# A change to a kernel

A Trainium2 kernel in raw Bass. Each change is traced through the code before it is run; then its result is given, and at the end why.

## The inputs

From the reference program:

~~~python
kernel_name = 'mk_xattn_ffn_d1_seqx_r8_4cc2b4'
~~~

The reference program's inputs, by name, type and shape:

~~~text
x: float32 [64, 128, 128]
ctx_1024: float32 [64, 77, 128]
L0_xattn_W_ih: float32 [512, 256]
L0_xattn_W_hh: float32 [512, 128]
L0_xattn_b_ih: float32 [512]
L0_xattn_b_hh: float32 [512]
L0_xattn_Wq: float32 [128, 128]
L0_xattn_Wout: float32 [128, 256]
L0_xattn_b_out: float32 [128]
L0_ffn_gate_w: float32 [8, 128]
L0_ffn_gate_b: float32 [8]
L0_ffn_expert_w: float32 [8, 128, 128]
L0_ffn_expert_b: float32 [8, 128]
~~~

## The kernel

This version passes the check below. Parts that the changes do not touch are left out, as marked.

~~~python
from contextlib import ExitStack
import numpy as np
import concourse.bass as bass
from concourse import mybir
ALU = mybir.AluOpType
ACT = mybir.ActivationFunctionType
AX_X = mybir.AxisListType.X
F32 = mybir.dt.float32
BF16 = mybir.dt.bfloat16
B, T, D, S, E = 64, 128, 128, 77, 8
H = D
EPS = 1e-5
G = 2
NB = B // G
NC = NB // 2
J = 4
R = NB // J
NP = R // 2
PAIRS = B // 2
SA = 64
SB = S - SA
PC = 2 * S
TC = 2 * SB
PAD = (R - 2) * NC
U = 2
STEPS2 = T // U
TURNS = T * G
BIG = 1e30
FG = 4
FTILES = B // FG
FV = FG - 1
C_ID = 0
C_SEL = C_ID + 128
C_SEL2 = C_SEL + NB
C_FOLD = C_SEL2 + NB
C_MASK = C_FOLD + B
C_OWN = C_MASK + 2
C_BIG = C_OWN + 2 * NB
C_ONE = C_BIG + PC
C_ALL = C_ONE + NB
SLOT = (1, 2, 3, 0)
WEIGHT_FACTORS = (0.5, 0.5, 1.0, 0.5, 0.5, 0.5, 1.0, 0.5, 0.25, 0.25, 0.5, 0.25)
def constants():
    c = np.zeros((128, C_ALL), np.float32)
    c[:, C_ID:C_ID + 128] = np.eye(128)
    for pair in range(NC):
        for half in range(2):
            row = 32 * (pair // NP) + 2 * (pair % NP) + half
            c[row, C_SEL + half * NC + pair] = 1
            c[row, C_SEL2 + 2 * pair + half] = 1
    for r in range(128):
        c[r, C_FOLD + r % B] = 1.0 / T
    c[32:, C_MASK + 0] = -1
    c[64:, C_MASK + 1] = -1
    c[:, C_OWN:C_OWN + NB] = 1
    for i in range(NP):
        for j in range(J):
            first = C_OWN + NB + R * j + 2 * i
            c[32 * i:32 * i + TC, first:first + 2] = 1
    for col in range(PC):
        half = col // SA if col < 2 * SA else (col - 2 * SA) // SB
        for j in range(J):
            c[32 * j + 1 - half:32 * j + R:2, C_BIG + col] = BIG
    c[[0, 32, 64], C_ONE:C_ONE + NB] = 1
    return c
def xattn_moe(nc, x_tbd, ctx_dup, w_gates, b_ih, b_hh, w_q, w_out, b_out,
              gate_w, gate_b, expert_w, expert_b, consts, out):
    x_tb = x_tbd.rearrange("t b d -> (t b) d")
    with ExitStack() as ctx:
        def sb(name, shape, dt):
            return ctx.enter_context(nc.sbuf_tensor(name, shape, dt))
        def sem(name):
            return ctx.enter_context(nc.semaphore(name))
        cst = sb("cst", [128, C_ALL], F32)
        ident = cst[:, C_ID:C_ID + 128]
        sel = cst[:, C_SEL:C_SEL + NB]
        sel2 = cst[:, C_SEL2:C_SEL2 + NB]
        fold = cst[:, C_FOLD:C_FOLD + B]
        big = cst[:, C_BIG:C_BIG + PC]
        own = cst[:, C_OWN:C_OWN + 2 * NB]
        def mask(n):
            return cst[:, C_MASK + n:C_MASK + n + 1]
# ... lines 83 to 91 left out
        wg = sb("wg", [128, 3, J, 4, 32], F32)
        wh = sb("wh", [128, 128], F32)
# ... lines 94 to 96 left out
        bh = sb("bh", [128, 4, 128], F32)
        bhi = sb("bhi", [128, 4, 128], BF16)
        b3 = sb("b3", [128, J, 4, 32], BF16)
        ones = sb("ones", [128, NB], BF16)
        onesf = sb("onesf", [B, 128], F32)
        bo = sb("bo", [128, 1], F32)
        ew = sb("ew", [128, E, 128], F32)
        eb = sb("eb", [128, E], F32)
        gw = sb("gw", [128, E], F32)
        gb = sb("gb", [B, E], F32)
# ... lines 107 to 111 left out
        hT = [sb(f"hT{g}", [128, PAD + NB], F32) for g in range(G)]
# ... lines 113 to 120 left out
        xb = sb("xb", [128, D], F32)
# ... lines 122 to 129 left out
        mhalf = sb("mhalf", [128, 1], F32)
        xn = sb("xn", [128, D], F32)
        xT = [sb(f"xT{n}", [128, U * B], F32) for n in range(2)]
        y = sb("y", [128, D], F32)
        z = sb("z", [128, D], F32)
        zsum = sb("zsum", [128, D], F32)
        pooled = sb("pooled", [128, B], F32)
        lg = sb("lg", [B, E], F32)
# ... lines 138 to 151 left out
        res = sb("res", [128, 2, FG, D], F32)
        bank = [ctx.enter_context(nc.psum_tensor(f"bank{n}", [128, 512], F32)) for n in range(8)]
        ps_gates = [bank[g][:, 0:128] for g in range(G)]
        ps_atT = [bank[g][:, 128:128 + NB] for g in range(G)]
        ps_row = [bank[2 + g][:, 0:PC] for g in range(G)]
        ps_a = [bank[2 + g][:, 256:256 + 2 * NB] for g in range(G)]
        ps_val = [bank[4 + g][:, 0:128] for g in range(G)]
        ps_xT = bank[6][:, 0:128]
        ps_zT = bank[6][:, 128:256]
        ps_y = bank[7][:, 0:128]
        s_kw = sem("kv_weights_loaded")
        s_bw = sem("biases_loaded")
        s_w = sem("weights_loaded")
        s_ctx = [sem(f"context_loaded{n}") for n in range(4)]
        s_ew = sem("expert_weights_loaded")
        s_ms = sem("memsets_done")
        s_pm = sem("pool_memsets_done")
        s_ws = sem("weights_scaled")
        s_b = sem("bias_chain")
        s_ct2 = sem("context_tails_packed")
        s_kp = sem("key_products")
        s_kc = sem("keys_copied")
        s_vp = sem("value_products")
        s_vc = sem("values_copied")
        s_gates = sem("gates_ready")
        s_tg = sem("gates_tanh")
# ... lines 178 to 194 left out
        s_x1 = sem("ln1_stats")
        s_x2 = sem("ln1_mean_var")
        s_xv = sem("ln1_var_eps")
        s_xs = sem("ln1_rstd")
        s_xn = sem("ln1_ready")
        s_xT = sem("ln1_transposed")
        s_xc = sem("ln1_copied")
        s_xb = sem("xb_loaded")
        s_yT = sem("attn_pair_transposed")
        s_y = sem("y_ready")
        s_y1 = sem("ln2_stats")
# ... lines 206 to 211 left out
        s_zc = sem("z_stored")
        s_gt = sem("gating_tensor")
        s_gv = sem("gating_vector")
# ... lines 215 to 228 left out
        def pair_of(columns, c, i):
            first = PAD + c - 2 * i * NC
            return columns[:, first:first + (2 * i + 1) * NC + 1:NC]
        def pairs_of(g, c, n, first, count):
            return ctxT[:, g * NB:(g + 1) * NB, first:first + count]\
                .rearrange("p (f c) s -> p c f s", f=2)[:, c:c + n, :, :]
        @block.sync
        def _(sp):
            sp.dma_start(wo[:, :], w_out).then_inc(s_kw, 16)
            sp.dma_start(wq[:, :], w_q).then_inc(s_kw, 16)
            sp.dma_start(cst[:, :], consts).then_inc(s_kw, 16)
            for n in range(4):
                part = slice(n * B // 4, (n + 1) * B // 4)
                sp.dma_start(ctxT[:, part, :], ctx_dup[:, part, :]).then_inc(s_ctx[n], 16)
            sp.dma_start(xb[:, :], x_tb[0:128, :]).then_inc(s_xb, 16)
            sp.dma_start(ew[:, :, :], expert_w).then_inc(s_ew, 16)
            sp.dma_start(eb[:, :], expert_b).then_inc(s_ew, 16)
            sp.dma_start(gw[:, :], gate_w).then_inc(s_ew, 16)
            sp.dma_start(gb[:, :], gate_b).then_inc(s_ew, 16)
            def load_xa(n):
                sp.wait_ge(s_xn, n)
                sp.dma_start(xa[:, :], x_tb[n * 128:(n + 1) * 128, :]).then_inc(s_xa, 16)
            load_xa(1)
            load_xa(2)
            for n in range(STEPS2):
                if n >= 1:
                    sp.wait_ge(s_y, n)
                    sp.dma_start(xb[:, :], x_tb[n * 128:(n + 1) * 128, :]).then_inc(s_xb, 16)
                if n + 3 < STEPS2:
                    load_xa(n + 3)
            def load_x(tile):
                sp.dma_start(xo[:, tile % 2, :, :], x_tbd[:, tile * FG:(tile + 1) * FG, :])\
                    .then_inc(s_xo[tile % 2], 16)
            for tile in range(2):
                load_x(tile)
            for tile in range(FTILES):
                sp.wait_ge(s_fr, tile + 1)
                sp.dma_start(out[:, tile * FG:(tile + 1) * FG, :], res[:, tile % 2, :, :])\
                    .then_inc(s_out[tile % 2], 16)
                sp.wait_ge(s_out[tile % 2], 16 * (tile // 2 + 1))
                if tile + 2 < FTILES:
                    load_x(tile + 2)
        @block.gpsimd
        def _(pool):
            pool.memset(mhalf[:, :], -0.5).then_inc(s_pm, 1)
            pool.memset(zsum[:, :], 0.0).then_inc(s_zs, 1)
            pool.wait_ge(s_pm, 1)
            def pack_tails(g):
                for n in range(2):
                    pool.wait_ge(s_ctx[2 * g + n], 16)
                pool.tensor_copy(ctx_tails[:, g * NC:(g + 1) * NC, :, :], pairs_of(g, 0, NC, SA, SB)).then_inc(s_ct2, 1)
            def rstd1(n):
                pool.wait_ge(s_x2, n + 1)
                pool.tensor_scalar(ve1[:, :], mv1[:, 1:2], EPS, None, ALU.add).then_inc(s_xv, 1)
                pool.wait_ge(s_xv, n + 1)
                pool.tensor_tensor(rs1[:, :], ve1[:, :], mhalf[:, :], ALU.pow).then_inc(s_xs, 1)
            def rstd2(n):
                pool.wait_ge(s_y2, n + 1)
                pool.tensor_scalar(ve2[:, :], mv2[:, 1:2], EPS, None, ALU.add).then_inc(s_yv, 1)
                pool.wait_ge(s_yv, n + 1)
                pool.tensor_tensor(rs2[:, :], ve2[:, :], mhalf[:, :], ALU.pow).then_inc(s_ys, 1)
            def add_z(n):
                pool.wait_ge(s_z, n + 1)
                pool.wait_ge(s_zs, n + 1)
                pool.tensor_tensor(zsum[:, :], zsum[:, :], z[:, :], ALU.add).then_inc(s_zs, 1)
            rstd1(0)
            for g in range(G):
                pack_tails(g)
            rstd1(1)
            for n in range(STEPS2):
                if n + 2 < STEPS2:
                    rstd1(n + 2)
                if n >= 2:
                    add_z(n - 2)
                if n >= 1:
                    rstd2(n - 1)
            add_z(STEPS2 - 2)
            rstd2(STEPS2 - 1)
            add_z(STEPS2 - 1)
            pool.wait_ge(s_gv, 5)
            for n in range(FTILES):
                for e in range(E):
# ... lines 311 to 328 left out
        def _(act):
            act.dma_start(xa[:, :], x_tb[0:128, :]).then_inc(s_xa, 16)
            act.dma_start(bi[:, :, :], b_ih).then_inc(s_bw, 16)
            act.dma_start(bh[:, :, :], b_hh).then_inc(s_bw, 16)
            act.dma_start(bo[:, :], b_out).then_inc(s_bw, 16)
            act.dma_start(wf[:, :, :], w_gates).then_inc(s_w, 16)
            def copy_xT(n):
                act.wait_ge(s_xT, n + 1)
                act.copy(xT[n % 2][:, :], ps_xT).then_inc(s_xc, 1)
            def store_z(n):
                act.wait_ge(s_zT, n + 1)
                act.copy(zT[:, :, n * U:(n + 1) * U].rearrange("p b u -> p u b"),
                         ps_zT.rearrange("p (u b) -> p u b", u=U)).then_inc(s_zc, 1)
            copy_xT(0)
            for n in range(10):
                act.wait_ge(s_kp, n + 1)
                if n < 8:
                    to, part = keys[:, 4 * n:4 * n + 4, 0:2 * SA], bank[n % 2][:, :]
                    part = part.rearrange("p (q c) -> p q c", q=4)
                else:
                    to = keys[:, 16 * (n - 8):16 * (n - 7), 2 * SA:]
                    part = bank[n % 2][:, 0:NC * TC].rearrange("p (q c) -> p q c", q=16)
                act.activation(to, part, ACT.Copy, scale=-0.5).then_inc(s_kc, 1)
            def exps(k, g):
                act.wait_ge(s_mx, k + 1)
                act.activation(expo[g][:, :], masked[g][:, :], ACT.Exp, bias=neg_max[g][:, 0:1], scale=-1.0).then_inc(s_ex, 1)
            def gates_tanh(k, g):
                act.wait_ge(s_gates, k + 1)
                act.activation(tg[g][:, 0:4, :].rearrange("p m h -> p (m h)"), ps_gates[g], ACT.Tanh)\
                    .then_inc(s_tg, 1)
            def c_tanh(k, g):
                act.wait_ge(s_c, k + 1)
                act.activation(tc[g][:, :], c2[g], ACT.Tanh, scale=0.5).then_inc(s_tc, 1)
            def scale_values(t):
                act.wait_ge(s_vl, 2 * t + 1)
                act.wait_ge(s_rd, 2 * t + 1)
                act.activation(vs[0][:, :], ps_val[0], ACT.Copy, scale=rden[0][:, 0:1]).then_inc(s_vs[0], 1)
            def attn(k, t, g):
                act.wait_ge(s_aT, k + 1)
                act.activation(attn_all[:, t, g * NB:(g + 1) * NB], ps_atT[g], ACT.Tanh, bias=bo[:, 0:1])\
                    .then_inc(s_at, 1)
            act.wait_ge(s_bw, 48)
            for t in range(T):
                gates_tanh(2 * t, 0)
                if t >= 1:
                    attn(2 * t - 1, t - 1, 1)
                c_tanh(2 * t, 0)
                gates_tanh(2 * t + 1, 1)
                c_tanh(2 * t + 1, 1)
                if t % 2 == 0 and t // 2 + 1 < STEPS2:
                    copy_xT(t // 2 + 1)
                if t % 2 == 1 and t >= 5:
                    store_z(t // 2 - 2)
                exps(2 * t, 0)
                exps(2 * t + 1, 1)
                scale_values(t)
                attn(2 * t, t, 0)
            attn(TURNS - 1, T - 1, 1)
            store_z(STEPS2 - 2)
            store_z(STEPS2 - 1)
            act.wait_ge(s_gv, 3)
            act.activation(ge[:, :], lg[:, :], ACT.Exp, bias=ntop[:, 0:1]).then_inc(s_ga, 1)
            for n in range(FTILES):
                for e in range(E):
                    k = n * E + e
                    act.wait_ge(s_fp, k + 1)
                    for_vector, for_pool = bank[k % 4][:, 0:FV * T], bank[k % 4][:, FV * T:]
                    if k >= 4:
                        act.wait_ge(s_fm, k - 3)
                    act.activation(gl[:, k % 4, :], for_pool, ACT.Gelu, bias=eb[:, e:e + 1]).then_inc(s_fh, 1)
                    act.activation(for_vector, for_vector, ACT.Gelu, bias=eb[:, e:e + 1]).then_inc(s_fg, 1)
        @block.vector
        def _(dve):
            dve.memset(onesf[:, :], 1.0)
            for g in range(G):
                dve.memset(c2[g], 0.0)
                dve.memset(hT[g][:, :], 0.0)
                dve.memset(aw[g][:, :], 0.0)
                dve.memset(bank[2 + g][:, :], 0.0).then_inc(s_ms, 1)
            dve.wait_ge(s_kw, 48)
            dve.tensor_copy(ones[:, :], cst[:, C_ONE:C_ONE + NB]).then_inc(s_ms, 1)
            def ln1_stats(n):
                dve.wait_ge(s_xa, 16 * (n + 1))
                dve.bn_stats(st1[:, :], xa[:, :]).then_inc(s_x1, 1)
            def ln1_mean_var(n):
                dve.wait_ge(s_x1, n + 1)
                dve.bn_aggr(mv1[:, :], st1[:, :]).then_inc(s_x2, 1)
            def ln1_apply(n):
                dve.wait_ge(s_xs, n + 1)
                if n >= 1:
                    dve.wait_ge(s_xT, n)
                dve.tensor_scalar(xn[:, :], xa[:, :], mv1[:, 0:1], rs1[:, 0:1], ALU.subtract, ALU.mult)\
                    .then_inc(s_xn, 1)
            ln1_stats(0)
            ln1_mean_var(0)
# ... lines 424 to 429 left out
            dve.wait_ge(s_bw, 48)
            dve.tensor_tensor(bi[:, :, :], bi[:, :, :], bh[:, :, :], ALU.add).then_inc(s_b, 1)
            dve.wait_ge(s_b, 1)
            for m in (0, 1, 3):
# ... lines 434 to 437 left out
            dve.scalar_tensor_tensor(out=bh[:, :, :], in0=bhi[:, :, :], scalar=mask(0), in1=bi[:, :, :],
                                     op0=ALU.mult, op1=ALU.add).then_inc(s_b, 1)
            dve.wait_ge(s_b, 6)
            dve.tensor_copy(bhi[:, :, :], bh[:, :, :]).then_inc(s_b, 1)
            dve.wait_ge(s_b, 7)
            for m in range(4):
                dve.scalar_tensor_tensor(
                    out=b3[:, :, SLOT[m], :], in0=bhi[:, m, :].rearrange("p (q h) -> p q h", q=J), scalar=mask(1),
                    in1=bh[:, m, :].rearrange("p (q h) -> p q h", q=J), op0=ALU.mult, op1=ALU.add)\
                    .then_inc(s_ws, 1)
            ln1_stats(1)
            ln1_mean_var(1)
            ln1_apply(1)
            for n in range(10):
                dve.wait_ge(s_vp, n + 1)
                if n < 8:
                    dve.tensor_copy(vals[:, 4 * n:4 * n + 4, :].rearrange("p q c -> p (q c)"), bank[4 + n % 2][:, :])\
                        .then_inc(s_vc, 1)
                else:
                    dve.tensor_copy(tails[:, J * (n - 8):J * (n - 7), :].rearrange("p q c -> p (q c)"),
                                    bank[2 + n % 2][:, :]).then_inc(s_vc, 1)
            def row_max(k, g):
                dve.wait_ge(s_sc, k + 1)
                dve.tensor_tensor_reduce(masked[g][:, :], ps_row[g], big, 1.0, 3e38, ALU.add, ALU.min,
                                         neg_max[g][:, :]).then_inc(s_mx, 1)
            def c_terms(k, g):
                dve.wait_ge(s_tg, k + 1)
                dve.scalar_tensor_tensor(out=terms[g][:, :, :], in0=tg[g][:, 1:3, :], scalar=1.0, in1=tg[g][:, 3:5, :],
                                         op0=ALU.add, op1=ALU.mult).then_inc(s_ct, 1)
                dve.wait_ge(s_ct, k + 1)
                dve.scalar_tensor_tensor(out=c2[g], in0=terms[g][:, 1, :], scalar=0.5,
                                         in1=terms[g][:, 0, :], op0=ALU.mult, op1=ALU.add).then_inc(s_c, 1)
            def place_weights(k, g):
                dve.wait_ge(s_eT, k + 1)
                dve.tensor_tensor(aw[g][:, PAD:], ps_a[g], own, ALU.mult).then_inc(s_a, 1)
            def h_out(k, g):
                dve.wait_ge(s_tc, k + 1)
                dve.scalar_tensor_tensor(out=h2[g][:, :], in0=tg[g][:, 0, :], scalar=1.0, in1=tc[g][:, :],
                                         op0=ALU.add, op1=ALU.mult).then_inc(s_h, 1)
                dve.wait_ge(s_h, k + 1)
                dve.transpose(hT[g][:, PAD:], h2[g][:, :]).then_inc(s_hT, 1)
            def sum_exp(k, g):
                dve.wait_ge(s_ex, k + 1)
                dve.tensor_reduce(den[g][:, :], expo[g][:, :], AX_X, ALU.add).then_inc(s_dn, 1)
            def one_over_sum(k, g):
                dve.wait_ge(s_dn, k + 1)
                dve.reciprocal(rden[g][:, :], den[g][:, :]).then_inc(s_rd, 1)
            def scale_values(k, g):
                dve.wait_ge(s_vl, k + 1)
                dve.wait_ge(s_rd, k + 1)
                dve.tensor_scalar(vs[g][:, :], ps_val[g], rden[g][:, 0:1], None, ALU.mult).then_inc(s_vs[g], 1)
            def ln2_add(n):
                dve.wait_ge(s_yT, n + 1)
                dve.wait_ge(s_xb, 16 * (n + 1))
                dve.tensor_tensor(y[:, :], ps_y, xb[:, :], ALU.add).then_inc(s_y, 1)
            def ln2_stats(n):
                dve.wait_ge(s_y, n + 1)
                dve.bn_stats(st2[:, :], y[:, :]).then_inc(s_y1, 1)
            def ln2_mean_var(n):
                dve.wait_ge(s_y1, n + 1)
                dve.bn_aggr(mv2[:, :], st2[:, :]).then_inc(s_y2, 1)
            def ln2_apply(n):
                dve.wait_ge(s_ys, n + 1)
                if n >= 1:
                    dve.wait_ge(s_zT, n)
                    dve.wait_ge(s_zs, n + 1)
                dve.tensor_scalar(z[:, :], y[:, :], mv2[:, 0:1], rs2[:, 0:1], ALU.subtract, ALU.mult)\
                    .then_inc(s_z, 1)
            for t in range(T):
# ... lines 507 to 514 left out
                sum_exp(ka, 0)
                place_weights(ka, 0)
                row_max(kb, 1)
                if t % 2 == 0 and n + 2 < STEPS2:
                    ln1_stats(n + 2)
                    ln1_mean_var(n + 2)
                if t % 2 == 1 and n >= 1:
                    ln2_add(n - 1)
                if t % 2 == 1 and n + 2 < STEPS2:
                    ln1_apply(n + 2)
                one_over_sum(ka, 0)
                place_weights(kb, 1)
                sum_exp(kb, 1)
                one_over_sum(kb, 1)
                if t % 2 == 0 and n >= 2:
                    ln2_apply(n - 2)
                if t % 2 == 1 and n >= 1:
                    ln2_stats(n - 1)
                    ln2_mean_var(n - 1)
            scale_values(TURNS - 1, 1)
            ln2_apply(STEPS2 - 2)
            ln2_add(STEPS2 - 1)
            ln2_stats(STEPS2 - 1)
            ln2_mean_var(STEPS2 - 1)
            ln2_apply(STEPS2 - 1)
            dve.wait_ge(s_gt, 1)
            dve.tensor_copy(pooled[:, :], bank[4][:, 0:B]).then_inc(s_gv, 1)
            dve.wait_ge(s_gt, 2)
            dve.wait_ge(s_ew, 64)
            dve.tensor_tensor(lg[:, :], bank[4][0:B, B:B + E], gb[:, :], ALU.add).then_inc(s_gv, 1)
            dve.wait_ge(s_gv, 2)
            dve.max(top[:, :], lg[:, :]).then_inc(s_gv2, 1)
            dve.wait_ge(s_gv2, 1)
            dve.tensor_scalar(ntop[:, :], top[:, 0:1], -1.0, None, ALU.mult).then_inc(s_gv, 1)
            dve.tensor_scalar(keep[:, :], lg[:, :], top[:, 1:2], None, ALU.is_ge).then_inc(s_gv2, 1)
            dve.wait_ge(s_ga, 1)
            dve.wait_ge(s_gv2, 2)
            dve.tensor_tensor(gk[:, :], ge[:, :], keep[:, :], ALU.mult).then_inc(s_gv2, 1)
            dve.wait_ge(s_gv2, 3)
            dve.tensor_reduce(gs[:, :], gk[:, :], AX_X, ALU.add).then_inc(s_gv2, 1)
            dve.wait_ge(s_gv2, 4)
            dve.reciprocal(gr[:, :], gs[:, :]).then_inc(s_gv2, 1)
# ... lines 557 to 559 left out
            dve.tensor_tensor(gd[:, :, :], ge[:, :].unsqueeze(1).to_broadcast([B, B, E]),
                              cst[0:B, C_ID:C_ID + B].unsqueeze(2).to_broadcast([B, B, E]), ALU.mult)\
                .then_inc(s_gv, 1)
            dve.wait_ge(s_gt, 3)
            dve.tensor_copy(gates[:, :, :], bank[5][:, :].rearrange("p (b e) -> p b e", e=E)).then_inc(s_gv, 1)
            dve.wait_ge(s_gv, 5)
            def copy_gates(n):
                dve.tensor_copy(tile_gates[:, n % 2, :, :], gates[:, n * FG:(n + 1) * FG, :]).then_inc(s_fc, 1)
# ... lines 568 to 582 left out
            def result(n):
                dve.wait_ge(s_fT, n + 1)
                dve.wait_ge(s_xo[n % 2], 16 * (n // 2 + 1))
                if n >= 2:
                    dve.wait_ge(s_out[n % 2], 16 * (n // 2))
                dve.tensor_tensor(res[:, n % 2, :, :], bank[6 + n % 2][:, :].rearrange("p (b d) -> p b d", b=FG),
                                  xo[:, n % 2, :, :], ALU.add).then_inc(s_fr, 1)
            copy_gates(0)
            for n in range(FTILES):
# ... lines 592 to 599 left out
        def _(pe):
            mm = pe.matmul
            pe.wait_ge(s_kw, 48)
            pe.wait_ge(s_xn, 1)
            pe.transpose(ps_xT, xn[:, :], ident).then_inc(s_xT, 1)
            for n in range(10):
                g, c = divmod(4 * n, NC) if n < 8 else (n - 8, 0)
                if n < 8:
                    if n % 4 == 0:
                        for part in range(2):
                            pe.wait_ge(s_ctx[2 * g + part], 16)
                    of_keys, width = pairs_of(g, c, 4, 0, SA), 8 * SA
                else:
                    pe.wait_ge(s_ct2, g + 1)
                    of_keys, width = ctx_tails[:, g * NC:(g + 1) * NC, :, :].rearrange("p c f s -> p (c f s)"), NC * TC
                if n >= 2:
                    pe.wait_ge(s_kc, n - 1)
                mm(bank[n % 2][:, 0:width], wq[:, :], of_keys, start=True, stop=True).then_inc(s_kp, 1)
                if n >= 2:
                    pe.wait_ge(s_vc, n - 1)
                for q in range(4):
# ... lines 621 to 624 left out
                    else:
                        for i in range(NP):
                            last = mm(bank[2 + n % 2][32 * i:32 * i + TC, 128 * q:128 * q + 128],
                                      ctx_tails[:, g * NC + NP * q + i, :, :].rearrange("p f s -> p (f s)"), wo[:, :],
                                      start=True, stop=True)
                last.then_inc(s_vp, 1)
            def quadrant(n):
                return slice(32 * n, 32 * n + 32)
            def rows_of(j, rows):
                return slice(32 * j, 32 * j + rows)
            def x_gates(t, g):
                pe.wait_ge(s_xc, t // U + 1)
                of_x = xT[t // U % 2][:, (t % U) * B + g * NB:(t % U) * B + (g + 1) * NB]
                for q in range(J):
                    mm(ps_gates[g][quadrant(q), :], ones[:, :], b3[:, q, :, :], start=True, stop=False,
                       skip_group_check=True)
                for q in range(J):
                    last = mm(ps_gates[g][quadrant(q), :], of_x, wg[:, 0, q, :, :], start=False, stop=False,
                              skip_group_check=True)
                return last
            def attn_gates(k, t, g):
                pe.wait_ge(s_at, k - 1)
                of_attn = attn_all[:, t - 1, g * NB:(g + 1) * NB]
                for q in range(J):
                    last = mm(ps_gates[g][quadrant(q), :], of_attn, wg[:, 1, q, :, :], start=False, stop=True,
                              skip_group_check=True)
                last.then_inc(s_gates, 1)
            def h_uses(g, is_last):
                of_h = hT[g][:, PAD:]
                if not is_last:
                    for q in range(J):
                        mm(ps_gates[g][quadrant(q), :], of_h, wg[:, 2, q, :, :], start=False, stop=False,
                           skip_group_check=True)
                for q in range(J):
                    mm(ps_atT[g][quadrant(q), :], wh[:, quadrant(q)], of_h, start=is_last, stop=False,
                       skip_group_check=True)
            def scores(g, pairs):
                for i in pairs:
                    for j in range(J):
                        width = 2 * i + 2
                        last = mm(ps_row[g][rows_of(j, width), :], pair_of(hT[g], j * NP + i, i),
                                  keys[:, g * J * NP + j * NP + i, :], start=(i == NP - 1), stop=(i == 0),
                                  skip_group_check=True)
                return last
            def transpose_exp(k, g):
                pe.wait_ge(s_ex, k + 1)
                for q in range(J):
                    mm(ps_a[g][quadrant(q), 0:NB], expo[g][:, quadrant(q)], sel, start=True, stop=True,
                       skip_group_check=True)
                for i in range(NP):
                    last = mm(ps_a[g][rows_of(i, TC), NB:], expo[g][:, 2 * SA:], sel2, start=True, stop=True,
                              skip_group_check=True)
                last.then_inc(s_eT, 1)
            def tail_values(k, g):
                pe.wait_ge(s_a, k + 1)
                for j in range(J):
                    mm(ps_val[g][rows_of(j, R), :], aw[g][:, PAD + NB + R * j:PAD + NB + R * (j + 1)],
                       tails[:, g * J + j, :], start=True, stop=False, skip_group_check=True)
            def values(g, pairs):
                for i in pairs:
                    for j in range(J):
                        width = 2 * i + 2
                        last = mm(ps_val[g][rows_of(j, width), :], pair_of(aw[g], j * NP + i, i),
                                  vals[:, g * J * NP + j * NP + i, :], start=False, stop=(i == 0),
                                  skip_group_check=True)
                return last
            def transpose_attn(k, g):
                pe.wait_ge(s_vs[g], k // G + 1)
                for q in range(J):
                    last = mm(ps_atT[g][quadrant(q), :], vs[g][:, quadrant(q)], sel, start=False, stop=True,
                              skip_group_check=True)
                last.then_inc(s_aT, 1)
            def transpose_x(n):
                pe.wait_ge(s_xn, n + 1)
                pe.wait_ge(s_xc, n)
                if n >= 4:
                    pe.wait_ge(s_zc, n - 3)
                pe.transpose(ps_xT, xn[:, :], ident).then_inc(s_xT, 1)
            def transpose_y(n):
                pe.wait_ge(s_at, 4 * n + 4)
                if n >= 1:
                    pe.wait_ge(s_y, n)
                pe.transpose(ps_y, attn_all[:, n * U:(n + 1) * U, :].rearrange("p u b -> p (u b)"), ident)\
                    .then_inc(s_yT, 1)
            def transpose_z(n):
                pe.wait_ge(s_z, n + 1)
                pe.wait_ge(s_xc, min(n + 4, STEPS2))
                if n >= 1:
                    pe.wait_ge(s_zc, n)
                pe.transpose(ps_zT, z[:, :], ident).then_inc(s_zT, 1)
            pe.wait_ge(s_ws, 5)
            pe.wait_ge(s_ms, G + 1)
            pe.wait_ge(s_kc, 10)
            for g in range(G):
                x_gates(0, g).then_inc(s_gates, 1)
            pe.wait_ge(s_vc, 10)
            for t in range(T):
                ka, kb = 2 * t, 2 * t + 1
                if t >= 1:
                    attn_gates(ka, t, 0)
                    h_uses(1, False)
                    transpose_attn(kb - 2, 1)
                if t % 2 == 0 and t // 2 + 1 < STEPS2:
                    transpose_x(t // 2 + 1)
                if t % 2 == 1 and t >= 3:
                    transpose_y(t // 2 - 1)
                if t % 2 == 1 and t >= 5:
                    transpose_z(t // 2 - 2)
                if t >= 1:
                    attn_gates(kb, t, 1)
                if t + 1 < T:
                    pe.wait_ge(s_tg, ka + 1)
                    x_gates(t + 1, 0)
                pe.wait_ge(s_hT, ka + 1)
                scores(0, (3, 2, 1, 0)).then_inc(s_sc, 1)
                if t + 1 < T:
                    pe.wait_ge(s_tg, kb + 1)
                    x_gates(t + 1, 1)
                pe.wait_ge(s_hT, kb + 1)
                scores(1, (3, 2, 1))
                transpose_exp(ka, 0)
                scores(1, (0,)).then_inc(s_sc, 1)
                h_uses(0, t == T - 1)
                tail_values(ka, 0)
                values(0, (3, 2, 1))
                transpose_exp(kb, 1)
                values(0, (0,)).then_inc(s_vl, 1)
                tail_values(kb, 1)
                values(1, (3,))
                transpose_attn(ka, 0)
                values(1, (2, 1, 0)).then_inc(s_vl, 1)
            h_uses(1, True)
            transpose_attn(TURNS - 1, 1)
            transpose_z(STEPS2 - 2)
            transpose_y(STEPS2 - 1)
            transpose_z(STEPS2 - 1)
            pe.wait_ge(s_zs, STEPS2 + 1)
            pe.wait_ge(s_ew, 64)
            mm(bank[4][:, 0:B], zsum[:, :], fold, start=True, stop=True).then_inc(s_gt, 1)
            pe.wait_ge(s_gv, 1)
            mm(bank[4][0:B, B:B + E], pooled[:, :], gw[:, :], start=True, stop=True).then_inc(s_gt, 1)
            pe.wait_ge(s_gv, 4)
            mm(bank[5][:, :], onesf[:, :], gd[:, :, :].rearrange("p b e -> p (b e)"), start=True, stop=True)\
                .then_inc(s_gt, 1)
            pe.wait_ge(s_zc, STEPS2)
            def tile_back(n):
                pe.wait_ge(s_fv, (n + 1) * E * FV)
                pe.wait_ge(s_fx, (n + 1) * E)
                if n >= 2:
                    pe.wait_ge(s_fr, n - 1)
                for q in range(FG):
                    last = pe.transpose(bank[6 + n % 2][:, q * 128:(q + 1) * 128], acc[:, n % 2, q, :], ident)
                last.then_inc(s_fT, 1)
            for n in range(FTILES):
                for e in range(E):
# ... lines 780 to 788 left out
def kernel(x, ctx_1024, L0_xattn_W_ih, L0_xattn_W_hh, L0_xattn_b_ih, L0_xattn_b_hh, L0_xattn_Wq,
# ... lines 790 to 800 left out
    def bias_rows(b):
        rows = np.zeros((128, 4 * 128), np.float32)
        rows[[0, 32, 64]] = np.asarray(b)
        return rows.reshape(128, 4, 128)
# ... lines 805 to 821 left out
    ins = {k: nc.dram_tensor(f"in_{k}", v.shape, mybir.dt.from_np(v.dtype), kind="ExternalInput").ap()
           for k, v in arrays.items()}
    out = nc.dram_tensor("out", (T, B, D), F32, kind="ExternalOutput").ap()
# ... lines 825 to 828 left out
~~~

## The check

Each version is built for the chip and then run in the instruction-level simulator with its race detector on. The run must end, and the outputs must be finite and agree with the reference within bounds. A version can fail by a data race, a semaphore race, a deadlock, NaN or inf, wrong values, a read of memory that it has not written, or a refusal by the build. The simulator fills memory that was never written with NaN and refuses most reads of bytes that still belong to an earlier tile.

## Change 1, to the kernel above

~~~diff
--- before.py
+++ after.py
@@ -29,6 +29,7 @@
 FG = 4
 FTILES = B // FG
 FV = FG - 1
+SPREAD = 16 * U * G * J
 C_ID = 0
 C_SEL = C_ID + 128
 C_SEL2 = C_SEL + NB
@@ -37,7 +38,7 @@
 C_OWN = C_MASK + 2
 C_BIG = C_OWN + 2 * NB
 C_ONE = C_BIG + PC
-C_ALL = C_ONE + NB
+C_ALL = C_ONE + 128
 SLOT = (1, 2, 3, 0)
 WEIGHT_FACTORS = (0.5, 0.5, 1.0, 0.5, 0.5, 0.5, 1.0, 0.5, 0.25, 0.25, 0.5, 0.25)
 def constants():
@@ -61,7 +62,7 @@
         half = col // SA if col < 2 * SA else (col - 2 * SA) // SB
         for j in range(J):
             c[32 * j + 1 - half:32 * j + R:2, C_BIG + col] = BIG
-    c[[0, 32, 64], C_ONE:C_ONE + NB] = 1
+    c[[0, 32, 64], C_ONE:C_ONE + 128] = 1
     return c
 def xattn_moe(nc, x_tbd, ctx_dup, w_gates, b_ih, b_hh, w_q, w_out, b_out,
               gate_w, gate_b, expert_w, expert_b, consts, out):
@@ -97,7 +98,7 @@
         bh = sb("bh", [128, 4, 128], F32)
         bhi = sb("bhi", [128, 4, 128], BF16)
         b3 = sb("b3", [128, J, 4, 32], BF16)
-        ones = sb("ones", [128, NB], BF16)
+        ones = sb("ones", [128, 128], BF16)
         onesf = sb("onesf", [B, 128], F32)
         bo = sb("bo", [128, 1], F32)
         ew = sb("ew", [128, E, 128], F32)
@@ -130,6 +131,8 @@
         mhalf = sb("mhalf", [128, 1], F32)
         xn = sb("xn", [128, D], F32)
         xT = [sb(f"xT{n}", [128, U * B], F32) for n in range(2)]
+        x_rows = sb("x_rows", [128, J * 128], F32)
+        x_gates = [sb(f"x_gates{n}", [128, U * G, 128], F32) for n in range(2)]
         y = sb("y", [128, D], F32)
         z = sb("z", [128, D], F32)
         zsum = sb("zsum", [128, D], F32)
@@ -152,13 +155,14 @@
         res = sb("res", [128, 2, FG, D], F32)
         bank = [ctx.enter_context(nc.psum_tensor(f"bank{n}", [128, 512], F32)) for n in range(8)]
         ps_gates = [bank[g][:, 0:128] for g in range(G)]
-        ps_atT = [bank[g][:, 128:128 + NB] for g in range(G)]
+        ps_atT = [bank[2 + g][:, 384:384 + NB] for g in range(G)]
         ps_row = [bank[2 + g][:, 0:PC] for g in range(G)]
         ps_a = [bank[2 + g][:, 256:256 + 2 * NB] for g in range(G)]
         ps_val = [bank[4 + g][:, 0:128] for g in range(G)]
         ps_xT = bank[6][:, 0:128]
-        ps_zT = bank[6][:, 128:256]
-        ps_y = bank[7][:, 0:128]
+        ps_zT = bank[4][:, 128:256]
+        ps_y = bank[5][:, 128:256]
+        ps_xg = bank[7][:, :]
         s_kw = sem("kv_weights_loaded")
         s_bw = sem("biases_loaded")
         s_w = sem("weights_loaded")
@@ -199,6 +203,11 @@
         s_xn = sem("ln1_ready")
         s_xT = sem("ln1_transposed")
         s_xc = sem("ln1_copied")
+        s_xp = sem("x_gates_summed")
+        s_xe = sem("x_gates_copied")
+        s_xg = [sem(f"x_gates_spread{n}") for n in range(2)]
+        s_in = [sem(f"x_gates_placed{g}") for g in range(G)]
+        s_go = sem("gate_banks_opened")
         s_xb = sem("xb_loaded")
         s_yT = sem("attn_pair_transposed")
         s_y = sem("y_ready")
@@ -248,14 +257,28 @@
             def load_xa(n):
                 sp.wait_ge(s_xn, n)
                 sp.dma_start(xa[:, :], x_tb[n * 128:(n + 1) * 128, :]).then_inc(s_xa, 16)
+            def spread(n):
+                sp.wait_ge(s_xe, n + 1)
+                if n >= 2:
+                    for g in range(G):
+                        sp.wait_ge(s_in[g], 2 * n - 2)
+                for ug in range(U * G):
+                    for q in range(J):
+                        sp.dma_start(x_gates[n % 2][32 * q:32 * q + 32, ug, :],
+                                     x_rows[32 * ug:32 * ug + 32, 128 * q:128 * q + 128]).then_inc(s_xg[n % 2], 16)
             load_xa(1)
             load_xa(2)
+            spread(0)
+            load_xa(3)
+            spread(1)
             for n in range(STEPS2):
-                if n >= 1:
-                    sp.wait_ge(s_y, n)
-                    sp.dma_start(xb[:, :], x_tb[n * 128:(n + 1) * 128, :]).then_inc(s_xb, 16)
-                if n + 3 < STEPS2:
-                    load_xa(n + 3)
+                if n + 4 < STEPS2:
+                    load_xa(n + 4)
+                if n + 2 < STEPS2:
+                    spread(n + 2)
+                if n + 1 < STEPS2:
+                    sp.wait_ge(s_y, n + 1)
+                    sp.dma_start(xb[:, :], x_tb[(n + 1) * 128:(n + 2) * 128, :]).then_inc(s_xb, 16)
             def load_x(tile):
                 sp.dma_start(xo[:, tile % 2, :, :], x_tbd[:, tile * FG:(tile + 1) * FG, :])\
                     .then_inc(s_xo[tile % 2], 16)
@@ -294,15 +317,15 @@
             rstd1(0)
             for g in range(G):
                 pack_tails(g)
-            rstd1(1)
+            for n in range(1, 4):
+                rstd1(n)
             for n in range(STEPS2):
-                if n + 2 < STEPS2:
-                    rstd1(n + 2)
-                if n >= 2:
-                    add_z(n - 2)
                 if n >= 1:
                     rstd2(n - 1)
-            add_z(STEPS2 - 2)
+                if n + 4 < STEPS2:
+                    rstd1(n + 4)
+                if n >= 1:
+                    add_z(n - 1)
             rstd2(STEPS2 - 1)
             add_z(STEPS2 - 1)
             pool.wait_ge(s_gv, 5)
@@ -339,6 +362,11 @@
                 act.wait_ge(s_zT, n + 1)
                 act.copy(zT[:, :, n * U:(n + 1) * U].rearrange("p b u -> p u b"),
                          ps_zT.rearrange("p (u b) -> p u b", u=U)).then_inc(s_zc, 1)
+            def copy_x_rows(n):
+                act.wait_ge(s_xp, n + 1)
+                if n >= 1:
+                    act.wait_ge(s_xg[(n - 1) % 2], SPREAD * ((n - 1) // 2 + 1))
+                act.copy(x_rows[:, :], ps_xg).then_inc(s_xe, 1)
             copy_xT(0)
             for n in range(10):
                 act.wait_ge(s_kp, n + 1)
@@ -349,13 +377,27 @@
                     to = keys[:, 16 * (n - 8):16 * (n - 7), 2 * SA:]
                     part = bank[n % 2][:, 0:NC * TC].rearrange("p (q c) -> p q c", q=16)
                 act.activation(to, part, ACT.Copy, scale=-0.5).then_inc(s_kc, 1)
+                if n == 4:
+                    copy_x_rows(0)
+                    copy_xT(1)
+                if n == 8:
+                    copy_x_rows(1)
             def exps(k, g):
                 act.wait_ge(s_mx, k + 1)
                 act.activation(expo[g][:, :], masked[g][:, :], ACT.Exp, bias=neg_max[g][:, 0:1], scale=-1.0).then_inc(s_ex, 1)
             def gates_tanh(k, g):
-                act.wait_ge(s_gates, k + 1)
+                if k < G:
+                    act.wait_ge(s_in[g], 1)
+                else:
+                    act.wait_ge(s_gates, k - 1)
                 act.activation(tg[g][:, 0:4, :].rearrange("p m h -> p (m h)"), ps_gates[g], ACT.Tanh)\
                     .then_inc(s_tg, 1)
+            def place_x_gates(t, g):
+                if t % U == 0:
+                    act.wait_ge(s_xg[t // U % 2], SPREAD * (t // U // 2 + 1))
+                if t >= 1:
+                    act.wait_ge(s_tg, 2 * t - 1 + g)
+                act.copy(ps_gates[g], x_gates[t // U % 2][:, t % U * G + g, :]).then_inc(s_in[g], 1)
             def c_tanh(k, g):
                 act.wait_ge(s_c, k + 1)
                 act.activation(tc[g][:, :], c2[g], ACT.Tanh, scale=0.5).then_inc(s_tc, 1)
@@ -368,19 +410,30 @@
                 act.activation(attn_all[:, t, g * NB:(g + 1) * NB], ps_atT[g], ACT.Tanh, bias=bo[:, 0:1])\
                     .then_inc(s_at, 1)
             act.wait_ge(s_bw, 48)
+            act.wait_ge(s_go, G)
+            for g in range(G):
+                place_x_gates(0, g)
             for t in range(T):
+                n = t // 2
                 gates_tanh(2 * t, 0)
                 if t >= 1:
                     attn(2 * t - 1, t - 1, 1)
                 c_tanh(2 * t, 0)
+                if t + 1 < T:
+                    place_x_gates(t + 1, 0)
                 gates_tanh(2 * t + 1, 1)
                 c_tanh(2 * t + 1, 1)
-                if t % 2 == 0 and t // 2 + 1 < STEPS2:
-                    copy_xT(t // 2 + 1)
-                if t % 2 == 1 and t >= 5:
-                    store_z(t // 2 - 2)
+                if t + 1 < T:
+                    place_x_gates(t + 1, 1)
+                if t % 2 == 0 and n >= 2:
+                    store_z(n - 2)
                 exps(2 * t, 0)
                 exps(2 * t + 1, 1)
+                if n + 2 < STEPS2:
+                    if t % 2 == 0:
+                        copy_xT(n + 2)
+                    else:
+                        copy_x_rows(n + 2)
                 scale_values(t)
                 attn(2 * t, t, 0)
             attn(TURNS - 1, T - 1, 1)
@@ -406,7 +459,7 @@
                 dve.memset(aw[g][:, :], 0.0)
                 dve.memset(bank[2 + g][:, :], 0.0).then_inc(s_ms, 1)
             dve.wait_ge(s_kw, 48)
-            dve.tensor_copy(ones[:, :], cst[:, C_ONE:C_ONE + NB]).then_inc(s_ms, 1)
+            dve.tensor_copy(ones[:, :], cst[:, C_ONE:C_ONE + 128]).then_inc(s_ms, 1)
             def ln1_stats(n):
                 dve.wait_ge(s_xa, 16 * (n + 1))
                 dve.bn_stats(st1[:, :], xa[:, :]).then_inc(s_x1, 1)
@@ -445,9 +498,6 @@
                     out=b3[:, :, SLOT[m], :], in0=bhi[:, m, :].rearrange("p (q h) -> p q h", q=J), scalar=mask(1),
                     in1=bh[:, m, :].rearrange("p (q h) -> p q h", q=J), op0=ALU.mult, op1=ALU.add)\
                     .then_inc(s_ws, 1)
-            ln1_stats(1)
-            ln1_mean_var(1)
-            ln1_apply(1)
             for n in range(10):
                 dve.wait_ge(s_vp, n + 1)
                 if n < 8:
@@ -456,6 +506,13 @@
                 else:
                     dve.tensor_copy(tails[:, J * (n - 8):J * (n - 7), :].rearrange("p q c -> p (q c)"),
                                     bank[2 + n % 2][:, :]).then_inc(s_vc, 1)
+                if n in (2, 4):
+                    ln1_stats(n // 2)
+                    ln1_mean_var(n // 2)
+                if n in (3, 6):
+                    ln1_apply(n // 3)
+            ln1_stats(3)
+            ln1_mean_var(3)
             def row_max(k, g):
                 dve.wait_ge(s_sc, k + 1)
                 dve.tensor_tensor_reduce(masked[g][:, :], ps_row[g], big, 1.0, 3e38, ALU.add, ALU.min,
@@ -515,33 +572,32 @@
                 sum_exp(ka, 0)
                 place_weights(ka, 0)
                 row_max(kb, 1)
-                if t % 2 == 0 and n + 2 < STEPS2:
-                    ln1_stats(n + 2)
-                    ln1_mean_var(n + 2)
-                if t % 2 == 1 and n >= 1:
+                if t % 2 == 0 and n >= 1:
                     ln2_add(n - 1)
-                if t % 2 == 1 and n + 2 < STEPS2:
-                    ln1_apply(n + 2)
+                if t % 2 == 0 and n + 3 < STEPS2:
+                    ln1_apply(n + 3)
+                if t % 2 == 1 and n + 4 < STEPS2:
+                    ln1_stats(n + 4)
+                    ln1_mean_var(n + 4)
                 one_over_sum(ka, 0)
                 place_weights(kb, 1)
                 sum_exp(kb, 1)
                 one_over_sum(kb, 1)
-                if t % 2 == 0 and n >= 2:
-                    ln2_apply(n - 2)
-                if t % 2 == 1 and n >= 1:
+                if t % 2 == 0 and n >= 1:
                     ln2_stats(n - 1)
                     ln2_mean_var(n - 1)
+                if t % 2 == 1 and n >= 1:
+                    ln2_apply(n - 1)
             scale_values(TURNS - 1, 1)
-            ln2_apply(STEPS2 - 2)
             ln2_add(STEPS2 - 1)
             ln2_stats(STEPS2 - 1)
             ln2_mean_var(STEPS2 - 1)
             ln2_apply(STEPS2 - 1)
             dve.wait_ge(s_gt, 1)
-            dve.tensor_copy(pooled[:, :], bank[4][:, 0:B]).then_inc(s_gv, 1)
+            dve.tensor_copy(pooled[:, :], bank[7][:, 0:B]).then_inc(s_gv, 1)
             dve.wait_ge(s_gt, 2)
             dve.wait_ge(s_ew, 64)
-            dve.tensor_tensor(lg[:, :], bank[4][0:B, B:B + E], gb[:, :], ALU.add).then_inc(s_gv, 1)
+            dve.tensor_tensor(lg[:, :], bank[7][0:B, B:B + E], gb[:, :], ALU.add).then_inc(s_gv, 1)
             dve.wait_ge(s_gv, 2)
             dve.max(top[:, :], lg[:, :]).then_inc(s_gv2, 1)
             dve.wait_ge(s_gv2, 1)
@@ -602,7 +658,31 @@
             pe.wait_ge(s_kw, 48)
             pe.wait_ge(s_xn, 1)
             pe.transpose(ps_xT, xn[:, :], ident).then_inc(s_xT, 1)
+            def transpose_x(n):
+                pe.wait_ge(s_xn, n + 1)
+                pe.wait_ge(s_xc, n)
+                pe.transpose(ps_xT, xn[:, :], ident).then_inc(s_xT, 1)
+            def x_gate_rows(n, half):
+                if half == 0:
+                    pe.wait_ge(s_xc, n + 1)
+                    if n >= 1:
+                        pe.wait_ge(s_xe, n)
+                to, part = ps_xg[:, 256 * half:256 * half + 256], slice(2 * half, 2 * half + 2)
+                mm(to, ones[:, :], b3[:, part, :, :].rearrange("p q m h -> p (q m h)"), start=True, stop=False,
+                   skip_group_check=True)
+                last = mm(to, xT[n % 2][:, :], wg[:, 0, part, :, :].rearrange("p q m h -> p (q m h)"),
+                          start=False, stop=True, skip_group_check=True)
+                if half == 1:
+                    last.then_inc(s_xp, 1)
             for n in range(10):
+                if n == 5:
+                    pe.wait_ge(s_ws, 5)
+                    pe.wait_ge(s_ms, G + 1)
+                if n in (5, 9):
+                    for half in range(2):
+                        x_gate_rows(n // 8, half)
+                if n == 5:
+                    transpose_x(1)
                 g, c = divmod(4 * n, NC) if n < 8 else (n - 8, 0)
                 if n < 8:
                     if n % 4 == 0:
@@ -632,16 +712,8 @@
                 return slice(32 * n, 32 * n + 32)
             def rows_of(j, rows):
                 return slice(32 * j, 32 * j + rows)
-            def x_gates(t, g):
-                pe.wait_ge(s_xc, t // U + 1)
-                of_x = xT[t // U % 2][:, (t % U) * B + g * NB:(t % U) * B + (g + 1) * NB]
-                for q in range(J):
-                    mm(ps_gates[g][quadrant(q), :], ones[:, :], b3[:, q, :, :], start=True, stop=False,
-                       skip_group_check=True)
-                for q in range(J):
-                    last = mm(ps_gates[g][quadrant(q), :], of_x, wg[:, 0, q, :, :], start=False, stop=False,
-                              skip_group_check=True)
-                return last
+            def open_gates(g):
+                mm(ps_gates[g], ident, ident, start=True, stop=True, skip_group_check=True).then_inc(s_go, 1)
             def attn_gates(k, t, g):
                 pe.wait_ge(s_at, k - 1)
                 of_attn = attn_all[:, t - 1, g * NB:(g + 1) * NB]
@@ -649,14 +721,14 @@
                     last = mm(ps_gates[g][quadrant(q), :], of_attn, wg[:, 1, q, :, :], start=False, stop=True,
                               skip_group_check=True)
                 last.then_inc(s_gates, 1)
-            def h_uses(g, is_last):
-                of_h = hT[g][:, PAD:]
-                if not is_last:
-                    for q in range(J):
-                        mm(ps_gates[g][quadrant(q), :], of_h, wg[:, 2, q, :, :], start=False, stop=False,
-                           skip_group_check=True)
+            def h_gates(t, g):
+                pe.wait_ge(s_in[g], t + 1)
                 for q in range(J):
-                    mm(ps_atT[g][quadrant(q), :], wh[:, quadrant(q)], of_h, start=is_last, stop=False,
+                    mm(ps_gates[g][quadrant(q), :], hT[g][:, PAD:], wg[:, 2, q, :, :], start=False, stop=False,
+                       skip_group_check=True)
+            def h_out(g):
+                for q in range(J):
+                    mm(ps_atT[g][quadrant(q), :], wh[:, quadrant(q)], hT[g][:, PAD:], start=True, stop=False,
                        skip_group_check=True)
             def scores(g, pairs):
                 for i in pairs:
@@ -694,75 +766,66 @@
                     last = mm(ps_atT[g][quadrant(q), :], vs[g][:, quadrant(q)], sel, start=False, stop=True,
                               skip_group_check=True)
                 last.then_inc(s_aT, 1)
-            def transpose_x(n):
-                pe.wait_ge(s_xn, n + 1)
-                pe.wait_ge(s_xc, n)
-                if n >= 4:
-                    pe.wait_ge(s_zc, n - 3)
-                pe.transpose(ps_xT, xn[:, :], ident).then_inc(s_xT, 1)
             def transpose_y(n):
                 pe.wait_ge(s_at, 4 * n + 4)
-                if n >= 1:
-                    pe.wait_ge(s_y, n)
                 pe.transpose(ps_y, attn_all[:, n * U:(n + 1) * U, :].rearrange("p u b -> p (u b)"), ident)\
                     .then_inc(s_yT, 1)
             def transpose_z(n):
                 pe.wait_ge(s_z, n + 1)
-                pe.wait_ge(s_xc, min(n + 4, STEPS2))
                 if n >= 1:
                     pe.wait_ge(s_zc, n)
                 pe.transpose(ps_zT, z[:, :], ident).then_inc(s_zT, 1)
-            pe.wait_ge(s_ws, 5)
-            pe.wait_ge(s_ms, G + 1)
+            for g in range(G):
+                open_gates(g)
             pe.wait_ge(s_kc, 10)
-            for g in range(G):
-                x_gates(0, g).then_inc(s_gates, 1)
             pe.wait_ge(s_vc, 10)
             for t in range(T):
+                n = t // 2
                 ka, kb = 2 * t, 2 * t + 1
                 if t >= 1:
                     attn_gates(ka, t, 0)
-                    h_uses(1, False)
+                    h_gates(t, 1)
+                    h_out(1)
                     transpose_attn(kb - 2, 1)
-                if t % 2 == 0 and t // 2 + 1 < STEPS2:
-                    transpose_x(t // 2 + 1)
-                if t % 2 == 1 and t >= 3:
-                    transpose_y(t // 2 - 1)
-                if t % 2 == 1 and t >= 5:
-                    transpose_z(t // 2 - 2)
+                if t % 2 == 0 and n + 2 < STEPS2:
+                    transpose_x(n + 2)
+                if t % 2 == 0 and n >= 2:
+                    transpose_z(n - 2)
+                if t % 2 == 1 and n + 2 < STEPS2:
+                    x_gate_rows(n + 2, 0)
                 if t >= 1:
                     attn_gates(kb, t, 1)
-                if t + 1 < T:
-                    pe.wait_ge(s_tg, ka + 1)
-                    x_gates(t + 1, 0)
+                if t % 2 == 0 and n >= 1:
+                    transpose_y(n - 1)
+                if t % 2 == 1 and n + 2 < STEPS2:
+                    x_gate_rows(n + 2, 1)
                 pe.wait_ge(s_hT, ka + 1)
                 scores(0, (3, 2, 1, 0)).then_inc(s_sc, 1)
-                if t + 1 < T:
-                    pe.wait_ge(s_tg, kb + 1)
-                    x_gates(t + 1, 1)
                 pe.wait_ge(s_hT, kb + 1)
                 scores(1, (3, 2, 1))
                 transpose_exp(ka, 0)
                 scores(1, (0,)).then_inc(s_sc, 1)
-                h_uses(0, t == T - 1)
+                if t + 1 < T:
+                    h_gates(t + 1, 0)
                 tail_values(ka, 0)
                 values(0, (3, 2, 1))
                 transpose_exp(kb, 1)
+                h_out(0)
                 values(0, (0,)).then_inc(s_vl, 1)
                 tail_values(kb, 1)
                 values(1, (3,))
                 transpose_attn(ka, 0)
                 values(1, (2, 1, 0)).then_inc(s_vl, 1)
-            h_uses(1, True)
+            h_out(1)
+            transpose_z(STEPS2 - 2)
             transpose_attn(TURNS - 1, 1)
-            transpose_z(STEPS2 - 2)
             transpose_y(STEPS2 - 1)
             transpose_z(STEPS2 - 1)
             pe.wait_ge(s_zs, STEPS2 + 1)
             pe.wait_ge(s_ew, 64)
-            mm(bank[4][:, 0:B], zsum[:, :], fold, start=True, stop=True).then_inc(s_gt, 1)
+            mm(bank[7][:, 0:B], zsum[:, :], fold, start=True, stop=True).then_inc(s_gt, 1)
             pe.wait_ge(s_gv, 1)
-            mm(bank[4][0:B, B:B + E], pooled[:, :], gw[:, :], start=True, stop=True).then_inc(s_gt, 1)
+            mm(bank[7][0:B, B:B + E], pooled[:, :], gw[:, :], start=True, stop=True).then_inc(s_gt, 1)
             pe.wait_ge(s_gv, 4)
             mm(bank[5][:, :], onesf[:, :], gd[:, :, :].rearrange("p b e -> p (b e)"), start=True, stop=True)\
                 .then_inc(s_gt, 1)
~~~

### Trace

1. The hunks, in order.
- Constants: `SPREAD` = 16·2·2·4 = 256; `C_ALL` and `ones` widen to 128 columns.
- Buffers: `x_rows` and two `x_gates` tiles are added.
- PSUM: `ps_atT` moves to bank 2+g, columns 384:416; `ps_zT` to bank 4 and `ps_y` to bank 5, columns 128:256; `ps_xg` is all of bank 7.
- Semaphores: `s_xp`, `s_xe`, `s_xg[2]`, `s_in[2]`, `s_go`.
- SP: `spread(n)`, 16 DMAs each; `load_xa` and `xb` are reordered.
- Pool: `rstd1` runs further ahead; `add_z` moves.
- ACT: `copy_x_rows`, `place_x_gates`, and a changed wait in `gates_tanh`.
- DVE: layer-norm work moves; the pooled and logit reads go to bank 7.
- PE: `x_gate_rows` enters the setup loop; `open_gates`, `h_gates` and `h_out` replace `x_gates` and `h_uses`; several waits go.

2. New constants and operands. C_ONE..C_ONE+128 is filled on rows 0, 32 and 64, and `ones` copies all 128 columns. `x_gate_rows` writes [128, 256] fp32 in bank 7, 1 KiB, inside one bank. The bias matmul has bf16 operands on both sides, and the x matmul has fp32 on both sides. The added SBUF is 2 KiB for `x_rows`, 4 KiB for `x_gates` and under 1 KiB more per partition; the total cannot be formed from the printed lines.

3. Setup, is there a cycle? PE at n=5 waits `s_ws` 5 and `s_ms` 3; DVE raises both before its ten copies. `x_gate_rows(0)` needs `s_xc` 1, which is raised before ACT's loop. `transpose_x(1)` needs `s_xn` 2, raised at DVE n=3, which needs only `s_vp` 4. ACT after n=4 waits `s_xp` 1, then `s_xT` 2; both come from PE at n=5, which itself needs only `s_kc` 4. PE at n=9 needs `s_xc` 2, `s_xe` 1 and `s_kc` 8. ACT after n=8 waits `s_xp` 2 and `s_xg[0]` 256; `spread(0)` follows `load_xa(2)`, which needs `s_xn` 2. Setup therefore advances.

4. Seeding the gates. ACT writes `ps_gates[g]`, then PE adds with start=False. The Trainium skill's PSUM page says that ScalarE writes leave the has_written bits alone, so the add works only where a matmul had set them. `open_gates` sets columns 0:128 in all four quadrants, `ident` being 128×128. Could a later start=True clear them? `ps_atT` has left banks 0 and 1, and the main loop has no other start=True there. The seed is thus added to.

5. What guards `open_gates`? The old order was `pe.wait_ge(s_kc, 10)` and then `x_gates(0, g)`, whose start=True wrote banks 0 and 1. The new order is `for g in range(G): open_gates(g)` and only then `pe.wait_ge(s_kc, 10)`.
Those banks hold key products: n=8 writes `bank[0][:, 0:416]` and n=9 writes `bank[1][:, 0:416]` (NC·TC = 16·26). ACT reads them with `act.activation(to, part, ACT.Copy, scale=-0.5).then_inc(s_kc, 1)`, raising `s_kc` to 9 and 10.
The last `s_kc` wait PE passes before `open_gates` is at n=9: `pe.wait_ge(s_kc, n - 1)` = 8. It covers copies 0 to 7 only.

6. Could some other wait order copies 8 and 9 before it? At n=9 PE also waits `s_xc` 2 and `s_xe` 1, both from ACT work after copy 4, `s_ct2` 2 from Pool and `s_vc` 8 from DVE, which cover neither copy 8 nor copy 9. After the n=9 key matmul come sixteen tail-value matmuls into bank 3, then `open_gates(0)` and `open_gates(1)`, with no wait between. `s_go` makes ACT wait for PE, but ACT's wait stands after its copy loop and so gives PE nothing.
Copy 9 starts only after `s_kp` 10, raised by the n=9 key matmul; from that point ACT's read of `bank[1][:, 0:416]` and PE's identity write to `bank[1][:, 0:128]` are unordered. Copy 8 of bank 0 is likewise unordered with `open_gates(0)`. The bytes overlap, and the skill's PSUM page names a TensorE write against a ScalarE read on one bank and quadrant as a collision. This is a data race; where the write lands first, keys take identity values.

7. Main loop, t=0 to 5. `gates_tanh` for k<2 waits ACT's own `s_in` 1; for k=2 it waits `s_gates` 1 from `attn_gates(2)`. `h_gates(1, 0)` waits `s_in[0]` 2, raised by `place_x_gates(1, 0)` in t=0. SP: `load_xa(4)` needs `s_xn` 4 (DVE t=0); `spread(2)` needs `s_xe` 3 (ACT t=1) and `s_in` 2; `s_y` 1 comes at DVE t=2. `place_x_gates(4, 0)` needs `s_xg[0]` 512 at ACT t=3. No cycle appears. Is `s_xg` ambiguous? `spread(n+2)` waits until both placements of group n are in, so each count of 256 is complete before the next increments.

8. Moved banks. `transpose_z` into bank 4 follows `transpose_attn(ka, 0)` of the previous trip, whose `s_vs[0]` wait means ACT has read `ps_val[0]`. `store_z` precedes `exps`, and `tail_values(ka, 0)` follows them through `s_ex`, `s_eT` and `s_a`. `ps_y` in bank 5 is read by `ln2_add` before `place_weights(kb, 1)`, which gates `tail_values(kb, 1)`. In bank 2, `h_out(0)` comes after the `s_a` wait of `tail_values`, so the DVE reads are over; `scores` of the next trip follow the `s_at` wait of `attn_gates`. For bank 7, half 0 waits `s_xe`. These close.

9. Ranking. The missing order at `open_gates` is met before the first main trip and holds on every schedule, since no semaphore joins copies 8 and 9 to those writes. No build fault or deadlock shows in front of it. The forecast is a data race on PSUM banks 0 and 1.

Verdict before the run: it fails with a data race (chance of passing: 4 in 100).

### Result

The version failed with a data race.

~~~text
PsumBankConflict: PSUM bank conflict (core 0): PE WRITE(bank0) and the earlier Activation READ(bank0) both use PSUM bank 0, partitions 0-31, and nothing orders them: the earlier instruction is Activation instruction #17 and engine PE is only synchronized with Activation instructions through #16.
Prior Instruction I-3133 : ACT Activation wait:S[key_products]>=9 out=[dt.float32@keys_set+128:[[4928, 128], [154, 16], [1, 26]]] in=[dt.float32@bank0_set:[[512, 128], [1, 416]], 0, -0.5, 0] func=ActivationFunctionType.Copy  update:S[keys_copied]++1
Current Instruction I-13899 :  PE Matmult out=[dt.float32@bank0_set:[[512, 128], [1, 128]]] in=[dt.float32@cst_set:[[604, 128], [1, 128]], dt.float32@cst_set:[[604, 128], [1, 128]]] start_tensor_calc=True stop_tensor_calc=True tile_size=(128, 128) tile_position=(0, 0)  update:S[gate_banks_opened]++1
~~~

## Trying a fix

Steps 5 and 6 found this fault. The message's Activation #17, waiting `key_products` 9, is copy 8 reading bank0; synchronization stops at #16. The PE write is `open_gates(0)`. Bank1 repeats the slip through copy 9; both need `s_kc` 10 before either opening.

~~~diff
--- before.py
+++ after.py
@@ -776,7 +776,7 @@
                     pe.wait_ge(s_zc, n)
                 pe.transpose(ps_zT, z[:, :], ident).then_inc(s_zT, 1)
+            pe.wait_ge(s_kc, 10)
             for g in range(G):
                 open_gates(g)
-            pe.wait_ge(s_kc, 10)
             pe.wait_ge(s_vc, 10)
             for t in range(T):
~~~

Count 10 on `s_kc` covers both last key copies, so each identity write follows the read of its bank. ACT reaches `s_go` only after raising that count, and copy 9 needs only the already issued key product: no cycle forms. No space is added. The moved banks and the spread counts trace as ordered; a hidden fault in left-out lines or a later trip is the remaining risk. Chance of passing: 88 in 100.

The patched version passed the check.

The run confirms that the wait for ten copies, placed above both openings, clears the race; it was not run on a chip, and it proves no hunk separately. The patch cures the fault and gives up `open_gates(0)` overlapping copy 9. "both need `s_kc` 10" overstates: bank 0 needs 9. "copy 9 needs only the already issued key product" omits `copy_x_rows(1)`, ahead of it on ACT, with its waits on `s_xp` and `s_xg[0]`; PE has issued the work that raises `s_xp` to 2 before the moved wait, and `spread(0)` does not depend on that wait, so still no cycle forms.

## Why change 1 failed

On its engine, a semaphore wait orders only the instructions issued after it: scratch in PSUM may be overwritten once waits, direct or through another engine, cover all of its readers and every other earlier access to the same bank and quadrant. Before the change, `x_gates(0, g)` stood after `pe.wait_ge(s_kc, 10)`, which protected both banks.

The Trainium skill's PSUM page states the counterpart: a TensorE write and a ScalarE read of one bank and quadrant at once raise `PSUM_COLLISION`, and data may be wrong. Results on the chip can be wrong too (not run).

The trace in hindsight. The forecast was right. Step 5 decided it with "It covers copies 0 to 7 only"; step 6 showed that no other wait covers copies 8 and 9.

Step 3 has two false uses of "only". For `s_xn` 2 it says "which needs only `s_vp` 4"; the layer-norm chain to `ln1_apply(1)` also waits, among others, `s_xs` 2 and `s_xT` 1. For PE at n=5 it says "which itself needs only `s_kc` 4"; `x_gate_rows(0, ...)` and `transpose_x(1)` also wait `s_ws` 5, `s_ms` 3, `s_xc` 1 and `s_xn` 2, and the `s_kc` 4 wait comes after them. Its finding of no cycle stands. Step 1 is loose in saying that `C_ALL` widens to 128 columns: only its last field does, and `C_ALL` itself becomes 604. In step 6, "with no wait between" holds from the tail-value matmuls on; the `s_vc` 8 wait that the step names stands between the n=9 key matmul and them, and it covers neither copy 8 nor copy 9.

The patched version, which differs from the failing one only in the moved wait, passed the check. That agrees with the conclusions of steps 4, 7 and 8 in the simulator, without testing any of them alone.

To carry over. When a change adds or moves a write to PSUM banks that earlier work used as scratch, compare the waits that the writing engine has passed, directly or through another engine, with the count of the last copy out of each bank, since a wait placed after the write does not protect that write.
